# Cross-attention, top-2 mixture of experts, second cross-attention and FFN, 32 sequences

A Trainium2 kernel in raw Bass, and a series of changes to it. Each change is traced through the code, then its result is given.

The kernel runs a first cross-attention layer over 32 sequences as a software pipeline: in step `n` each engine works on several sequences between `n - 6` and `n + 3`, and `over_steps` or `straight_steps` issues steps -3 to 35. TensorE writes eight PSUM banks, ScalarE and VectorE drain them, GpSimd does part of the normalisation and scatters rows to expert regions, and SyncE moves operands through DRAM. Each stage has its own semaphores: `a` for attention, `rt` for routing, `b` for the experts, and `mix`, `c` and `d` for what follows. Most waits name a count per sequence, group or tile, so a buffer is reused only once its readers have raised theirs. Weights for the later stages are loaded in pieces during the first layer, on counters such as `ld_ffn` and `ld_kv`.

## The inputs

The reference program's inputs, by name, type and shape:

~~~text
x: float32 [32, 128, 128]
ctx_1024: float32 [32, 128, 128]
mask_BxS2_bf1: bool [32, 128]
mask_BxS_ik0: int32 [32, 128]
L0_xattn_Wq: float32 [128, 128]
L0_xattn_bq: float32 [128]
L0_xattn_Wk: float32 [128, 128]
L0_xattn_bk: float32 [128]
L0_xattn_Wv: float32 [128, 128]
L0_xattn_bv: float32 [128]
L0_xattn_Wo: float32 [128, 128]
L0_xattn_bo: float32 [128]
L0_ffn_w_gate: float32 [128, 8]
L0_ffn_w1: float32 [8, 128, 512]
L0_ffn_w2: float32 [8, 512, 128]
L1_xattn_Wq: float32 [128, 1024]
L1_xattn_Wkv: float32 [128, 2048]
L1_xattn_Wout: float32 [1024, 128]
L1_xattn_bout: float32 [128]
L1_ffn_w1: float32 [128, 512]
L1_ffn_b1: float32 [512]
L1_ffn_w2: float32 [512, 128]
L1_ffn_b2: float32 [128]
~~~

## The kernel

This version passes the check below. Parts that the changes do not touch are left out, as marked.

~~~python
import concourse.bass as bass
from concourse import mybir
from contextlib import ExitStack
FP32 = mybir.dt.float32
FP32R = mybir.dt.float32r
BF16 = mybir.dt.bfloat16
U8 = mybir.dt.uint8
U32 = mybir.dt.uint32
I32 = mybir.dt.int32
ALU = mybir.AluOpType
ACT = mybir.ActivationFunctionType
AXX = mybir.AxisListType.X
NB = 32
P = 128
NH = 16
G = 4
NU = NH // G
DH0 = P // NH
DH1 = 64
INNER = NH * DH1
PAIRS = INNER // P
NE = 8
HC = 4
REPS = 4
TILE = 2 * P
REGION = NB * P + TILE
MAX_TILES = 2 * NB * P // TILE + NE
EPS = 1e-5
KEYS_A = 5
KEYS_AHEAD = 12
FILL0 = 1e8
FILL1 = 1e6
PAIR_ROWS = 4 * 2 * DH0
ROWS = PAIR_ROWS + 3
KEY_LOADS = 3
# ... lines 36 to 44 left out
def over_steps(engine, step, first, last, ahead, behind=2, between=None, every=3):
    loop_start = (behind + 1) // 2
    loop_end = (NB - 1 - ahead) // 2
    for n in range(first, 2 * loop_start):
        step(n, n % 2)
    cuts = list(range(loop_start, loop_end, every)) + [loop_end] if between else [loop_start, loop_end]
    for k, (low, high) in enumerate(zip(cuts, cuts[1:])):
        if between:
            between(k)
        with engine.Fori(low, high) as i:
            step(i * 2, 0)
            step(i * 2 + 1, 1)
    if between:
        between(len(cuts) - 1)
    for n in range(2 * loop_end, last + 1):
        step(n, n % 2)
def straight_steps(step, first, last, ahead, behind, between=None, every=3):
    loop_start, loop_end = (behind + 1) // 2, (NB - 1 - ahead) // 2
    cuts = {2 * c: k for k, c in enumerate(list(range(loop_start, loop_end, every)) + [loop_end])}
    for n in range(first, last + 1):
        if between and n in cuts:
            between(cuts[n])
        step(n, n % 2)
def exists(m):
    return not isinstance(m, int) or 0 <= m < NB
def loads(m, p):
    return 8 * (m - p) + 16
def is_sequence(k, m):
    return isinstance(m, int) and m == k
def upto(m, each=1, item=0):
    count = each * m + item + 1
    return min(count, each * NB) if isinstance(m, int) else count
def is_first(n):
    return isinstance(n, int) and n == -1
def wait(engine, semaphore, value):
    if isinstance(value, int) and value <= 0:
        return
    engine.wait_ge(semaphore, value)
def build(nc, x, ctx_in, mask_keys, mask_queries, wq0, bq0, wk0, bk0, wv0, bv0, wo0, bo0,
          gate_w, moe_w1, moe_w2, wq1, wkv1, wout1, bout1, ffn_w1, ffn_b1, ffn_w2, ffn_b2, out, c_dram, xs, ys):
    ctx = ExitStack()
    with ctx:
        def sb(name, shape, dt=FP32):
            return ctx.enter_context(nc.sbuf_tensor(name, shape, dt))
        def sem(name):
            return ctx.enter_context(nc.semaphore(name))
        mk_dram = nc.dram_tensor("key_mask_rows", (NB, 3, P), FP32, kind="Internal").ap()
        v_dram = nc.dram_tensor("second_layer_values", (NB, P, INNER), FP32, kind="Internal").ap()
        ctx.enter_context(nc.allow_non_contiguous_dma(reason="small bias and weight layouts"))
        bank = [ctx.enter_context(nc.psum_tensor(f"bank{i}", [P, 512], FP32)) for i in range(8)]
        S_BANK, T_BANK = bank[0:2], bank[2:4]
        Y_BANK = (bank[4], bank[5], bank[6], bank[4])
        M_BANK, M2_BANK = bank[7], bank[5]
        O_BANK = bank[4][:, 3 * P:4 * P]
        FILL_BANK = bank[6]
# ... lines 100 to 108 left out
        X = sb("X", [P, NB, P])
# ... lines 110 to 125 left out
        YT = sb("YT", [P, 2, NH, P])
        VZ = YT[:, :, 0:PAIRS, :].rearrange("p a k (m w) -> p a (k m) w", w=DH1)
# ... lines 128 to 141 left out
        XN = sb("XN", [P, 2, P])
        CX = sb("CX", [P, 2, P])
        XCT = sb("XCT", [P, 2, 2, P])
        QF = sb("QF", [P, 2, NU, P])
        HF = sb("HF", [P, 2, NU, P])
        QC, KC, PARTS = QF[:, 0, 0, :], QF[:, 1, 0, :], HF[:, 0, :, :]
        wide = sb("wide", [P, 2 * 2 * PAIRS, P])
        XK = wide[:, 0:2, :]
        V_OUT = wide[:, PAIRS:2 * PAIRS, :].rearrange("p k s -> p (k s)")
        V1 = wide[:, 0:2 * PAIRS, :].rearrange("p (a k) s -> p a (k s)", a=2).rearrange("p a (h d) -> p a h d", h=NH)
        OT = wide[:, 2 * PAIRS:, :].rearrange("p (a k) s -> p a k s", a=2)
        OT0 = sb("OT0", [P, 2, P])
        RTS = sb("RTS", [P, P])
        RB = sb("RB", [P, P])
# ... lines 156 to 158 left out
        PR = sb("PR", [P, NU, G * P])
        PTC = w1[:, 0:NU, :]
        PT0 = [YT[:, g // 2, PAIRS + 4 * (g % 2):PAIRS + 4 * (g % 2) + 4, :].rearrange("p j s -> p (j s)") for g in range(NU)]
        XND = sb("XND", [P, P])
        XDT = sb("XDT", [P, P])
        H = sb("H", [P, 2, HC, P])
# ... lines 165 to 183 left out
        XL, XT, YB = (PR[:, k, 0:TILE].rearrange("p (h s) -> p h s", h=2) for k in range(3))
        gidx = sb("gidx", [P, 2, 2], U32)
        with ExitStack() as first_layer:
            KBD = first_layer.enter_context(nc.sbuf_tensor("KBD", [P, 2, PAIRS, 2, P], FP32R))
            QS = first_layer.enter_context(nc.sbuf_tensor("QS", [P, 2, PAIRS, P], FP32R))
        KEYS = sb("KEYS", [P, KEYS_A + 1, PAIRS, P])
        GY = QF[:, 0, :, :].rearrange("p (a i) s -> p a i s", a=2)
# ... lines 191 to 202 left out
        def wait_apart(engine, *counts):
            counts = [(s, v if isinstance(v, int) else engine.to_reg(v)) for s, v in counts]
            if not all(isinstance(v, int) for _, v in counts):
                engine.wait_ge(const_ready, 1)
            for s, v in counts:
                wait(engine, s, v)
        def names(prefix, words):
            return {w: sem(f"{prefix}_{w}") for w in words.split()}
# ... lines 211 to 222 left out
        def norm_dve_stats(dve, s, prev_x, m, p):
            if prev_x is not None:
                wait(dve, prev_x, m + 1)
            nc.vector.bn_stats(stats[:, p, :], X[:, m, :]).then_inc(s["stat"], 1)
            wait_apart(dve, (s["stat"], m + 1), (s["rstd"], m - 1))
            nc.vector.bn_aggr(mv[:, p, :], stats[:, p, :]).then_inc(s["var"], 1)
        def norm_pool(pool, s, m, p):
            p = 2 if s is d or s is rt else p
            wait_apart(pool, (s["var"], m + 1))
            nc.gpsimd.tensor_scalar(veps[:, p, :], mv[:, p, 1:2], EPS, None, ALU.add).then_inc(s["veps"], 1)
            wait(pool, s["veps"], m + 1)
            wait(pool, s["xn"], m if s is d or s is rt else m - 1)
            nc.gpsimd.tensor_tensor(rstd[:, p, :], veps[:, p, :], expo[:], ALU.pow).then_inc(s["rstd"], 1)
        def norm_dve_apply(dve, s, m, p):
            wait(dve, s["rstd"], m + 1)
            wait(dve, s["tr"], m - 1)
            nc.vector.tensor_scalar(XN[:, p, :], X[:, m, :], mv[:, p, 0:1], rstd[:, p, :],
                                    ALU.subtract, ALU.mult).then_inc(s["xn"], 1)
        def norm_alone_stats(dve, s, prev, m):
            wait_apart(dve, (prev, m + 1))
            nc.vector.bn_stats(stats[:, 2, :], X[:, bass.ds(m, 1), :].rearrange("p o d -> p (o d)")).then_inc(s["stat"], 1)
            wait_apart(dve, (s["stat"], m + 1), (s["rstd"], m))
            nc.vector.bn_aggr(mv[:, 2, :], stats[:, 2, :]).then_inc(s["var"], 1)
        def norm_alone_apply(dve, s, m):
            wait(dve, s["rstd"], m + 1)
            wait(dve, s["tr"], m)
            if s is rt:
                wait(dve, s["kept"], m)
            nc.vector.tensor_scalar(XND[:], X[:, bass.ds(m, 1), :].rearrange("p o d -> p (o d)"), mv[:, 2, 0:1],
                                    rstd[:, 2, :], ALU.subtract, ALU.mult).then_inc(s["xn"], 1)
        def load_ctx(sp, s, m, p):
            wait(sp, s["tr"], m - 1)
            sp.dma_start(CX[:, p, :], ctx_in[m]).then_inc(s[f"ctx{p}"], 16)
        def zero_last_tile(engine, e):
            fill = engine.value_load(fill_row[0:1, e:e + 1], min_val=e * REGION, max_val=e * REGION + NB * P)
            engine.dma_start(xs[bass.ds(fill, TILE), :].rearrange("(k p) d -> p k d", p=P),
                             zero[:].unsqueeze(1).broadcast_to([P, 2, P])).then_inc(ld_zero if e == 0 else rt["zeroed"], 16)
        def scale_pool(pool, s, m, p, g):
            wait(pool, s["rd"], NU * m + g + 1)
            unit = PR[:, g, :].rearrange("p (j k) -> p j k", j=G)
            nc.gpsimd.tensor_tensor(unit, unit, rden[:, p, G * g:G * g + G].unsqueeze(2).broadcast_to([P, G, P]),
                                    ALU.mult).then_inc(s["nm"], 1)
        def diagonal(p):
            first = VZ[:, p, 0:1, 0:DH0]
            return bass.AP(first.tensor, first.offset, [first.ap[0], [2 * DH1 + DH0, PAIRS], [DH1, 2], [1, DH0]])
        CTX_A, CTX_B = (t[:].bitcast(FP32).rearrange("p (k d) -> p k d", d=P) for t in (mk3, mk_bc))
        CT = H[:].rearrange("p a c s -> p (a c) s")
        def early(m):
            return isinstance(m, int) and m < KEYS_AHEAD
        def key_slot(m):
            if m < KEYS_A:
                return KEYS[:, m, :, :]
            if m < 9:
                return w2[:, 2 * (m - 5):2 * (m - 5) + 2, :, :].rearrange("p e c d -> p (e c) d")
            if m < 11:
                return w1[:, 2 * (m - 7):2 * (m - 7) + 2, :].rearrange("p e (c d) -> p (e c) d", d=P)
            return KEYS[:, KEYS_A, :, :]
        def spread(m_parity, operand):
            base = 2 * 4 * P * m_parity + 4 * P * operand
            return ys[base:base + 4 * P, :]
        @block.sync
        def _(sp):
            sp.dma_start(X[:, 0:2, :], x_v[:, 0:2, :]).then_inc(ld_x0, 16)
            for src, i in ((wq0, 0), (wk0, 1)):
                sp.dma_start(nat0[:, i, :], src).then_inc(ld_w0, 16)
            def early_loads(n):
                if n == -3:
                    for i, src in enumerate((bq0, bk0)):
                        sp.dma_start(bqk[:, i:i + 1], src.unsqueeze(1)).then_inc(ld_bqk, 16)
                    sp.dma_start(mk_bc[:, 0:4 * P], flat_mask[0:4 * P].partition_broadcast(P)).then_inc(ld_mask, 16)
                    sp.dma_start(mk3[0:3 * NB, 0:P], mask_keys.unsqueeze(0).broadcast_to([3, NB, P])).then_inc(ld_mask, 16)
                    for src, i in ((wv0, 2), (wo0, 3)):
                        sp.dma_start(nat0[:, i, :], src).then_inc(ld_w2, 16)
                    sp.dma_start(wv1[:], wkv1[:, INNER:]).then_inc(ld_kv, 16)
                    sp.dma_start(gw[:], gate_w).then_inc(ld_gate, 16)
                if n == -2:
                    sp.wait_ge(mk_made, 1)
                    sp.dma_start(mk_dram.rearrange("m r s -> r m s"), mk_rows[0:3 * NB, :]).then_inc(mk_stored, 16)
                if n == -1:
                    sp.dma_start(mk_bc[:, 4 * P:12 * P], flat_mask[4 * P:12 * P].partition_broadcast(P)).then_inc(ld_mk, 16)
                    sp.dma_start(mq_i[:], mask_queries).then_inc(ld_mk, 16)
                if n == 0:
                    sp.dma_start(X[:, 8:14, :], x_v[:, 8:14, :]).then_inc(ld_x2, 16)
                if n == 1:
                    sp.dma_start(X[:, 14:20, :], x_v[:, 14:20, :]).then_inc(ld_x2, 16)
                if n == 2:
                    sp.dma_start(mk_bc[:, 12 * P:], flat_mask[12 * P:].partition_broadcast(P)).then_inc(ld_x3, 16)
                if n == 3:
                    sp.dma_start(X[:, 20:26, :], x_v[:, 20:26, :]).then_inc(ld_x3, 16)
            piece = [None]
            def late_loads(k):
                piece[0] = k
                if k == 0:
                    sp.dma_start(X[:, 26:, :], x_v[:, 26:, :]).then_inc(ld_x3, 16)
                if k == 2:
                    for i, src in enumerate((bout1, ffn_b2)):
                        sp.dma_start(out_bias[:, i, :], src.partition_broadcast(P)).then_inc(ld_ffn, 16)
                    sp.wait_ge(mk_made, 1)
                    sp.dma_start(CTX_A[:, 0:KEYS_A, :], ctx_in[0:KEYS_A].rearrange("b s d -> s b d")).then_inc(ld_kv, 16)
                    sp.dma_start(fb1[:], ffn_b1.rearrange("(c p) -> p c", p=P)).then_inc(ld_ffn, 16)
            def load_piece(n):
                k = piece[0]
                if k in (0, 2):
                    e = bass.ds(n - (4 if k == 0 else 8), 1)
                    sp.dma_start(w1[:, e, :], moe_w1[e].rearrange("e d h -> d e h")).then_inc(ld_ffn, 16)
                if k in (1, 3):
                    e = bass.ds(n - (8 if k == 1 else 12), 1)
                    sp.dma_start(w2[:, e, :, :].rearrange("p e c d -> p (e c) d"),
                                 moe_w2[e].rearrange("e (c p) d -> p (e c) d", p=P)).then_inc(ld_ffn, 16)
                if k in (4, 5):
                    rows = bass.ds(n * TILE + 2 * NB * P - 20 * TILE, TILE)
                    sp.dma_start(ys[rows, :].rearrange("(k p) d -> p k d", p=P),
                                 zero[:].unsqueeze(1).broadcast_to([P, 2, P])).then_inc(rt["padded"], 16)
                if k == 4:
                    columns = bass.ds(n * 256 - 20 * 256, 256)
                    for i, src in enumerate((wq1, wkv1)):
                        sp.dma_start(wqk1[:, i, columns], src[:, columns]).then_inc(ld_w1, 16)
                if k == 5:
                    columns, chunk = bass.ds(n * P - 24 * P, P), bass.ds(n - 24, 1)
                    pair = bass.ds(n * 2 - 48, 2)
                    sp.dma_start(wout[:, pair, :], wout1.rearrange("(c p) d -> p c d", p=P)[:, pair, :]).then_inc(ld_w1, 16)
                    sp.dma_start(f1[:, columns], ffn_w1[:, columns]).then_inc(ld_ffn, 16)
                    sp.dma_start(f2[:, chunk, :], ffn_w2.rearrange("(c p) d -> p c d", p=P)[:, chunk, :]).then_inc(ld_ffn, 16)
            def move_bias_rows():
                sp.wait_ge(rows_zeroed, 1)
                sp.wait_ge(parts_ready, 1)
                for r in range(3):
                    sp.dma_start(brow[r:r + 1, :, :], brow_b[0:1, :, r, :]).then_inc(rows_moved, 16)
            def step0(n, p):
                q = 1 - p
                starting = isinstance(n, int) and n < 0
                if exists(n + 3) and not (starting and n == -1):
                    load_ctx(sp, a, n + 3, q)
                if isinstance(n, int) and n != -1:
                    early_loads(n)
                if exists(n + 1):
                    if isinstance(n, int) and n + 1 < 2:
                        sp.wait_ge(bd_zeroed, n + 2)
                    if is_sequence(0, n + 1):
                        sp.wait_ge(mk_stored, 16)
                    wait_apart(sp, (a["kw"], 16 * (n + 2)), (a["s"], NU * (n)))
                    for j in range(2):
                        rows = spread(q, 1).rearrange("(k j x) s -> j x k s", k=PAIRS, j=2)[j]
# ... lines 366 to 369 left out
                    sp.dma_start(QS[0:PAIR_ROWS, q, :, :].bitcast(FP32),
                                 spread(q, 0).rearrange("(k x) s -> x k s", k=PAIRS)).then_inc(a["qs"], 16)
                if starting and n == -1:
                    load_ctx(sp, a, 2, q)
# ... lines 374 to 379 left out
                    wait_apart(sp, (a["pjv"], 2 * (n + 2)))
                    sp.dma_start(v_dram[n + 1], V_OUT).then_inc(a["vst"], 16)
                if exists(n + 2):
                    wait_apart(sp, (a["ql"], n + 3), (a["qs"], 16 * (n + 1)))
                    for o in range(2):
                        sp.dma_start(spread(p, 0).rearrange("(c o i) s -> o c i s", o=2, i=2)[o],
                                     PARTS[:, 2 + o, :].unsqueeze(1).broadcast_to([P, 2, P])).then_inc(a["qw"], 16)
                if not isinstance(n, int):
                    load_piece(n)
                if starting and n == -1:
                    early_loads(n)
            over_steps(sp, step0, -3, NB + 3, 3, 4, late_loads, 2)
            sp.wait_ge(a["kc"], NB)
            sp.dma_start(CTX_B[:, 0:KEYS_AHEAD - KEYS_A, :],
                         ctx_in[KEYS_A:KEYS_AHEAD].rearrange("b s d -> s b d")).then_inc(ld_gate, 16)
            sp.wait_ge(rows_zeroed, 2)
            sp.wait_ge(rt["counts"], 1)
            zero_last_tile(sp, 0)
            sp.wait_ge(rt["tiles"], 1)
            first = sp.value_load(tile_start[0:1, 0:1], min_val=0, max_val=MAX_TILES)
            for e in range(NE):
# ... lines 401 to 408 left out
                with sp.Fori(first, last) as t:
                    row = nc.s_assert_within(t * TILE + shift, e * REGION, e * REGION + NB * P)
                    wait_apart(sp, (b["tr"], t))
                    sp.dma_start(XL, xs[bass.ds(row, TILE), :].rearrange("(p h) d -> p h d", h=2)).then_inc(b["xl"], 16)
                first = last
            total = first
            wait_apart(sp, (b["tr"], total))
            sp.dma_start(XL, xs[0:TILE, :].rearrange("(p h) d -> p h d", h=2)).then_inc(b["xl"], 16)
            wait_apart(sp, (b["xl"], total * 16 + 16))
# ... lines 418 to 432 left out
        def _(pool):
            nc.gpsimd.memset(ident[:], 0.0).then_inc(pool_self, 1)
            nc.gpsimd.memset(expo[:], -0.5)
            pool.wait_ge(pool_self, 1)
            nc.gpsimd.affine_select(out=ident[:], in_=ident[:], compare_op=ALU.not_equal, fill=1.0, base=0,
                                    pattern=[[-1, P]], channel_multiplier=1).then_inc(const_ready, 1)
            nc.gpsimd.memset(ones3[:], 1.0)
            nc.gpsimd.memset(brow[:], 0.0).then_inc(rows_zeroed, 1)
            flat_kbd = KBD[:].rearrange("p a k j s -> p a (k j s)").bitcast(FP32)
            nc.gpsimd.memset(flat_kbd[:, 0, :], 0.0).then_inc(bd_zeroed, 1)
            def late_constants(n):
                if n == -3:
                    pool.wait_ge(a["xn"], 1)
                    nc.gpsimd.memset(flat_kbd[:, 1, :], 0.0).then_inc(bd_zeroed, 1)
                if n == -2:
                    nc.gpsimd.memset(zero[:], 0.0).then_inc(rows_zeroed, 1)
                    nc.gpsimd.iota(iota_e[:], [[1, NE]], base=0, channel_multiplier=0, allow_small_or_imprecise_dtypes=True)
                    nc.gpsimd.iota(iota_t[:], [[TILE, NB - 1]], base=TILE, channel_multiplier=0, allow_small_or_imprecise_dtypes=True)
                    nc.gpsimd.memset(onesb[:], 1.0)
                    nc.gpsimd.memset(upper[:], 1.0).then_inc(pool_self, 1)
                    nc.gpsimd.iota(next_row[:], [[REGION, NE]], base=0, channel_multiplier=0, allow_small_or_imprecise_dtypes=True)
                    nc.gpsimd.iota(region[:], [[REGION, NE]], base=0, channel_multiplier=0, allow_small_or_imprecise_dtypes=True)
                    pool.wait_ge(pool_self, 2)
                    nc.gpsimd.affine_select(out=upper[:], in_=upper[:], compare_op=ALU.is_gt, fill=0.0, base=0,
                                            pattern=[[1, P]], channel_multiplier=-1).then_inc(rows_zeroed, 1)
            def keep_rows(m, p):
                if exists(m):
                    wait_apart(pool, (rt["xn"], m + 1), *([(rt[f"sc{p}"], 2 * loads(m - 2, p))] if exists(m - 2) else []))
                    nc.gpsimd.tensor_copy(XK[:, p, :], XND[:]).then_inc(rt["kept"], 1)
            def scatter_rows(m, p):
                if exists(m):
                    for k in range(2):
                        wait_apart(pool, (rt["placed"], m + 1), (rt["kept"], m + 1))
                        nc.gpsimd.indirect_dma_start(xs, bass.IndirectOffsetOnAxis(scat_idx[:, p, k:k + 1], 0), XK[:, p, :],
                                                     None).then_inc(rt[f"sc{p}"], 16)
                    nc.gpsimd.tensor_copy(slot_f[:, :, bass.ds(m, 1)], scat_idx[:, p, :].unsqueeze(2)).then_inc(rt["slots"], 1)
            def step0(n, p):
                q = 1 - p
                if exists(n - 1):
                    wait_apart(pool, (a["rd"], n), (a["rt"], n - 1))
                    nc.gpsimd.tensor_copy(RB[:].rearrange("p (t k d) -> p k t d", t=2, k=PAIRS),
                                          rden[:, q, :].rearrange("p (k t) -> p k t", k=PAIRS).unsqueeze(3)
                                          .broadcast_to([P, PAIRS, 2, DH0])).then_inc(a["rb"], 1)
                if exists(n - 2):
                    norm_pool(pool, rt, n - 2, p)
                if exists(n + 3):
                    norm_pool(pool, a, n + 3, q)
                if isinstance(n, int):
                    late_constants(n)
                if not is_sequence(NB + 2, n):
                    keep_rows(n - 3, q)
                    scatter_rows(n - 4, p)
                else:
                    scatter_rows(n - 4, p)
                    keep_rows(n - 3, q)
            over_steps(pool, step0, -3, NB + 3, 3, 4)
            pool.wait_ge(rows_zeroed, 2)
            pool.wait_ge(rt["counts"], 1)
            for e in range(1, NE):
                zero_last_tile(pool, e)
            pool.wait_ge(rt["tiles"], 1)
            total = pool.value_load(tile_start[0:1, NE:NE + 1], min_val=NE, max_val=MAX_TILES)
            pool.wait_ge(rt["padded"], 8 * 16)
            with pool.Fori(0, total) as t:
                wait_apart(pool, (b["yc0"], t + 1), (b["yc1"], t + 1))
                pool.dma_start(ys[bass.ds(t * TILE, TILE), :].rearrange("(p h) d -> p h d", h=2), YB).then_inc(b["st"], 16)
            pool.wait_ge(rt["final"], 1)
            pool.wait_ge(ld_ffn, 27 * 16)
            wait_apart(pool, (b["st"], total * 16))
            def step1(n, p):
# ... lines 503 to 505 left out
                if exists(n - 3):
                    wait_apart(pool, (d["xn"], n - 2))
                    xrow = X[:, bass.ds(n - 3, 1), :].rearrange("p o d -> p (o d)")
                    nc.gpsimd.tensor_tensor(xrow, xrow, out_bias[:, 1, :], ALU.add).then_inc(d["bias"], 1)
                if exists(n + 3):
                    wait_apart(pool, (mix["done"], n + 2))
                    nc.gpsimd.tensor_copy(gidx[:, q, :].unsqueeze(2), slot[:, :, bass.ds(n + 3, 1)]).then_inc(mix["idx"], 1)
                    wait_apart(pool, (mix["idx"], n + 4))
                    for i in range(2):
# ... lines 515 to 531 left out
        def _(act):
# ... lines 533 to 535 left out
            def read_xct(s, m, p, both, free_sem, free_count):
                M_BANK = M2_BANK if s is a else bank[7]
                act.wait_ge(s["tr"], m + 1)
                wait(act, free_sem, free_count)
                k = 2 if both else 1
                nc.scalar.activation(XCT[:, p, 0:k, :], M_BANK[:, 0:k * P].rearrange("p (k s) -> p k s", k=k),
                                     ACT.Copy).then_inc(s["xct"], 1)
            def exponentials(s, m, p, g):
                if s is a:
                    wait_apart(act, (s["mx"], NU * m + g + 1), (s["t"], NU * (m - 1) + g + 1))
                else:
                    act.wait_ge(s["mx"], NU * m + g + 1)
                for j in range(G):
                    h = G * g + j
                    scored = (S_BANK[g % 2] if s is a else PR[:, g, :])[:, j * P:(j + 1) * P]
                    last = nc.scalar.activation(PR[:, g, j * P:(j + 1) * P], scored, ACT.Exp,
                                                bias=nmx[:, p, h:h + 1], accum_out=den[:, p, h:h + 1])
                last.then_inc(s["e"], 1)
            def fill_rows(m, g):
                wait_apart(act, (c["s"], NU * m + g + 1), (c["t"], NU * (m - 1) + g + 1))
                nc.scalar.activation(PR[:, g, :], S_BANK[g % 2][:], ACT.Identity,
                                     bias=fill_q[:, bass.ds(m, 1)]).then_inc(c["sh"], 1)
            def read_PT(s, m, g):
                act.wait_ge(s["t"], NU * m + g + 1)
                wait(act, s["pv"], NU * (m - 1) + g + 1)
                nc.scalar.activation(PTC[:, g, :] if s is c else PT0[g], T_BANK[g % 2][:], ACT.Copy).then_inc(s["pt1"], 1)
            def read_v_half(m, half):
                act.wait_ge(a["pj"], 2 * m + half + 1)
                if half == 0:
                    wait_apart(act, (a["vst"], 16 * m))
                nc.scalar.activation(V_OUT[:, 512 * half:512 * half + 512], bank[6][:], ACT.Copy).then_inc(a["pjv"], 1)
            def step0(n, p):
                q = 1 - p
# ... lines 569 to 571 left out
                    exponentials(a, n, p, 0)
                if exists(n + 1):
                    read_v_half(n + 1, 0)
                if exists(n):
                    exponentials(a, n, p, 1)
                if exists(n - 1):
                    read_PT(a, n - 1, 3)
                if exists(n + 1):
                    read_v_half(n + 1, 1)
                if exists(n - 1):
                    act.wait_ge(a["rt"], n)
                    wait(act, a["oN"], n - 1)
                    nc.scalar.activation(RTS[:], M2_BANK[:, 2 * P:3 * P], ACT.Copy).then_inc(a["rts"], 1)
                if exists(n):
                    exponentials(a, n, p, 2)
                if exists(n + 2):
                    act.wait_ge(a["qc"], n + 3)
                    wait(act, a["qw"], 32 * (n + 2))
                    nc.scalar.activation(PARTS[:, 2, :].bitcast(FP32R), QC, ACT.Copy).then_inc(a["qh"], 1)
                if exists(n):
                    exponentials(a, n, p, 3)
                    read_PT(a, n, 1)
                if exists(n + 1):
                    act.wait_ge(a["v0"], n + 2)
                    wait(act, a["pv"], NU * (n))
                    nc.scalar.activation(diagonal(q), bank[4][:, 2 * P:3 * P].rearrange("p (k t d) -> p k t d", k=PAIRS, t=2),
                                         ACT.Copy).then_inc(a["vc"], 1)
            over_steps(act, step0, -3, NB + 3, 3, 4)
            def read_keys(m, half):
                act.wait_ge(kg["k"], 2 * m + half + 1)
                out = (bank[6], bank[1])[half] if m < KEYS_A else bank[half]
                nc.scalar.activation(key_slot(m)[:, 4 * half:4 * half + 4, :].rearrange("p c s -> p (c s)"), out[:],
                                     ACT.Copy).then_inc(kg["kc"], 1)
            def read_contexts(group, others, first_bank, fifth):
                act.wait_ge(set_pe, group + 3)
                nc.scalar.activation(CT[:, 0:4, :].rearrange("p c s -> p (c s)"), first_bank[:], ACT.Copy)
                nc.scalar.activation(CT[:, 4:4 + others, :].rearrange("p c s -> p (c s)"), fifth[:, 0:others * P],
                                     ACT.Copy).then_inc(set_copy, 1)
            read_contexts(0, KEYS_A - 4, bank[0], bank[6])
            for m in range(3):
                read_keys(m, 0)
                read_keys(m, 1)
            act.wait_ge(ld_w1, 12 * 16)
            nc.scalar.activation(wqk1[:, 0, :], wqk1[:, 0, :], ACT.Copy, scale=float(DH1) ** -0.5).then_inc(wq_scaled, 1)
            act.wait_ge(wo_strips, 2)
            nc.scalar.activation(fill_q[:], bank[0][:, 0:NB], ACT.Copy).then_inc(parts_ready, 1)
            read_keys(3, 0)
            read_keys(3, 1)
# ... lines 620 to 636 left out
                def read_heads(m, p, half):
                    act.wait_ge(c["pv"], NU * m + 2 * half + 2)
                    wait(act, c["o"], m - 1)
                    nc.scalar.activation(OT[:, p, 4 * half:4 * half + 4, :].rearrange("p c s -> p (c s)"), bank[5 + half][:],
                                         ACT.Copy).then_inc(c["oT"], 1)
# ... lines 642 to 666 left out
        def _(dve):
            chain = [0]
            def link(ins):
                chain[0] += 1
                ins.then_inc(dve_self, 1)
                dve.wait_ge(dve_self, chain[0])
# ... lines 673 to 684 left out
            def late_inputs(k):
                if k == 1:
                    dve.wait_ge(ld_x3, 48)
            def weights_and_masks(n):
                if n == -3:
                    dve.wait_ge(ld_x0, 16)
                if n == -2:
                    dve.wait_ge(set_pe, 1)
                    nc.vector.tensor_copy(wqkT[:].rearrange("p i c -> p (i c)"), bank[1][:, 0:2 * P]).then_inc(set_copy, 1)
                    nc.vector.memset(QS[PAIR_ROWS:ROWS, 1, :, :].bitcast(FP32), 1.0)
                    for r in range(3):
                        link(nc.vector.memset(mk_part[r * NB:(r + 1) * NB, :], bf16_parts(FILL0)[r]))
                    dve.wait_ge(ld_bqk, 32)
                    dve.wait_ge(ld_mask, 32)
                    link(nc.vector.tensor_scalar(bqk[:, 0:1], bqk[:, 0:1], float(DH0) ** -0.5, None, ALU.mult))
                    nc.vector.tensor_scalar(mk_rows[0:3 * NB, :], mk3[0:3 * NB, 0:P], -1.0, mk_part[0:3 * NB, 0:1],
                                            ALU.add, ALU.mult).then_inc(mk_made, 1)
                if n == -1:
                    dve.wait_ge(ld_x1, 16)
                if n == 0:
                    dve.wait_ge(set_pe, 2)
                    nc.vector.tensor_copy(wv0T[:], bank[2][:, 0:P])
                    nc.vector.tensor_copy(wo0T[:], bank[2][:, P:2 * P]).then_inc(set_copy, 1)
                    link(nc.vector.memset(VZ[:, 1], 0.0))
                if n == 2:
                    dve.wait_ge(ld_mk, 32)
                    dve.wait_ge(rows_zeroed, 3)
                if n == 3:
                    dve.wait_ge(ld_x2, 32)
                    link(nc.vector.tensor_scalar(mq_f[:, 0, :], mq_i[:], -1.0, 1.0, ALU.mult, ALU.add))
                    nc.vector.tensor_scalar(mq_f[:, 1, :], mq_f[:, 0, :], -FILL1, None, ALU.mult).then_inc(c_ready, 1)
            def row_max(s, m, p, g):
                dve.wait_ge(s["s"] if s is a else s["sh"], NU * m + g + 1)
                scored = S_BANK[g % 2][:] if s is a else PR[:, g, :]
                nc.vector.tensor_reduce(nmx[:, p, G * g:G * g + G], scored.rearrange("p (j k) -> p j k", j=G),
                                        AXX, ALU.max, negate=True).then_inc(s["mx"], 1)
            def sums_reciprocal(s, m, p, g):
                dve.wait_ge(s["e"], NU * m + g + 1)
                nc.vector.reciprocal(rden[:, p, G * g:G * g + G], den[:, p, G * g:G * g + G]).then_inc(s["rd"], 1)
            def read_PT(s, m, g):
                dve.wait_ge(s["t"], NU * m + g + 1)
                wait(dve, s["pv"], NU * (m - 1) + g + 1)
                nc.vector.tensor_copy(PTC[:, g, :] if s is c else PT0[g], T_BANK[g % 2][:]).then_inc(s["pt0"], 1)
            def step0(n, p):
                q = 1 - p
                if isinstance(n, int) and n not in (0, 1, 2):
                    weights_and_masks(n)
                if exists(n - 4):
                    wait(dve, rt["hot"], n - 3)
                    nc.vector.tensor_tensor(chosen[:], hot1[:, 0, :], hot1[:, 1, :], ALU.add).then_inc(rt["chosen"], 1)
                if exists(n + 1):
                    dve.wait_ge(a["qh"], n + 2)
                    wait(dve, a["qw"], 32 * (n + 1))
                    nc.vector.tensor_tensor(PARTS[:, 3, :].bitcast(FP32R), QC, PARTS[:, 2, :], ALU.subtract).then_inc(a["ql"], 1)
                if isinstance(n, int) and n == -1:
                    bias_rows()
                if isinstance(n, int) and n in (0, 1, 2):
                    weights_and_masks(n)
                if exists(n - 3):
                    dve.wait_ge(rt["tr"], n - 2)
                    wait(dve, rt["lg"], n - 3)
                    nc.vector.tensor_copy(XDT[:], M_BANK[:, 0:P]).then_inc(rt["xct"], 1)
                if exists(n + 3):
                    norm_dve_stats(dve, a, None, n + 3, q)
                if exists(n - 2):
                    dve.wait_ge(a["o"], n - 1)
                    xrow = X[:, bass.ds(n - 2, 1), :].rearrange("p o d -> p (o d)")
                    nc.vector.tensor_tensor(xrow, M2_BANK[:, 0:P], xrow, ALU.add).then_inc(a["x"], 1)
                if exists(n - 1):
                    dve.wait_ge(a["e"], NU * (n))
# ... lines 755 to 768 left out
                if exists(n - 4):
                    nc.vector.tensor_tensor(picked[:], hot1[:], place[:].unsqueeze(1).broadcast_to([P, 2, NE]),
                                            ALU.mult).then_inc(rt["picked"], 1)
                    wait(dve, rt["picked"], n - 3)
                    if exists(n - 6):
# ... lines 774 to 780 left out
                if exists(n + 2):
                    dve.wait_ge(a["kq"], n + 3)
                    nc.vector.scalar_tensor_tensor(KC, bank[4][:, 0:P], bqk[:, 1:2], mk_bc[:, bass.ds((n + 2) * P, P)],
                                                   ALU.add, ALU.mult).then_inc(a["kc"], 1)
                    dve.wait_ge(a["kc"], n + 3)
                    wait(dve, a["kw"], 16 * (n + 2))
                    nc.vector.tensor_copy(PARTS[:, 0, :].bitcast(FP32R), KC).then_inc(a["kh"], 1)
                    dve.wait_ge(a["kh"], n + 3)
                    nc.vector.tensor_tensor(PARTS[:, 1, :].bitcast(FP32R), KC, PARTS[:, 0, :], ALU.subtract).then_inc(a["kl"], 1)
                    dve.wait_ge(a["kq"], n + 3)
                    wait(dve, a["qh"], n + 2)
                    nc.vector.tensor_scalar(QC, bank[4][:, P:2 * P], float(DH0) ** -0.5, bqk[:, 0:1],
                                            ALU.mult, ALU.add).then_inc(a["qc"], 1)
                if exists(n):
                    row_max(a, n, p, 2)
                if exists(n - 3):
                    wait_apart(dve, (rt["top8"], n - 2))
                    nc.vector.max_index(top_e[:, n - 3, :], top_v[:, n - 3, :], M_BANK[:, 0:NE]).then_inc(rt["lgc"], 1)
                if exists(n - 2):
                    norm_alone_apply(dve, rt, n - 2)
                if exists(n - 3):
                    wait(dve, rt["lgc"], n - 2)
                    nc.vector.tensor_tensor(hot1[:], iota_e[:].unsqueeze(1).broadcast_to([P, 2, NE]),
                                            top_e[:, n - 3, 0:2].unsqueeze(2).broadcast_to([P, 2, NE]),
                                            ALU.is_equal).then_inc(rt["hot"], 1)
                if exists(n):
                    row_max(a, n, p, 3)
                    read_PT(a, n, 0)
                if exists(n + 3):
                    norm_dve_apply(dve, a, n + 3, q)
                if exists(n - 1):
                    dve.wait_ge(a["pv"], NU * (n))
                    dve.wait_ge(a["rts"], n)
                    wait(dve, a["o"], n - 2)
                    nc.vector.tensor_tensor(OT0[:, q, :], O_BANK, RTS[:], ALU.mult).then_inc(a["oN"], 1)
            straight_steps(step0, -3, NB + 3, 3, 4, late_inputs)
            dve.wait_ge(rt["slots"], NB)
# ... lines 818 to 820 left out
            nc.vector.tensor_copy(fill_row[:], next_row[:]).then_inc(rt["counts"], 1)
            nc.vector.tensor_tensor(gap[:], top_v[:, :, 1], top_v[:, :, 0], ALU.subtract).then_inc(rt["counts"], 1)
            link(nc.vector.tensor_tensor(place[:], next_row[:], region[:], ALU.subtract))
            span = route[3].rearrange("p n e -> p e n")[:, :, 0:NB - 1]
# ... lines 825 to 862 left out
                def read_y(m, p, g):
                    dve.wait_ge(c["y"], NU * m + g + 1)
                    wait(dve, c["s"], NU * (m - 1))
                    nc.vector.tensor_copy(YT[:, p, G * g:G * g + G, :].rearrange("p h s -> p (h s)"),
                                          Y_BANK[g][:]).then_inc(c["yc"], 3 if g == 2 and early(m) else 1)
                def add_experts(m, p, i, done):
                    xrow = X[:, bass.ds(m, 1), :].rearrange("p o d -> p (o d)")
                    nc.vector.scalar_tensor_tensor(xrow, GY[:, p, i, :], gate[:, i, bass.ds(m, 1)], xrow,
                                                   ALU.mult, ALU.add).then_inc(mix[done], 1)
# ... lines 872 to 935 left out
        def _(pe):
# ... lines 937 to 953 left out
            def transpose_in(s, m, p, both, m_free=None, m_count=0):
                M_BANK = M2_BANK if s is a else bank[7]
# ... lines 956 to 964 left out
            def transpose_unit(s, m, g):
                wait(pe, s["e"] if s is a else s["nm"], NU * m + g + 1)
                wait(pe, s[f"pt{g % 2}"], 2 * m + g // 2)
                for j in range(G):
                    last = nc.tensor.transpose(T_BANK[g % 2][:, j * P:(j + 1) * P], PR[:, g, j * P:(j + 1) * P], ident[:])
                last.then_inc(s["t"], 1)
            def turn_contexts(group, contexts, first_bank, other_bank):
                pe.wait_ge(ld_kv if group == 0 else ld_gate, 32)
                count = KEYS_A if group == 0 else KEYS_AHEAD - KEYS_A
                for i in range(count):
                    turned = nc.tensor.transpose((first_bank[:, i * P:(i + 1) * P] if i < 4 else other_bank[:, (i - 4) * P:(i - 3) * P]),
                                                 contexts[:, i, :], ident[:])
                turned.then_inc(set_pe, 1)
# ... lines 978 to 1001 left out
                def values(m, p):
                    for h in range(NH):
                        g, j = h // G, h % G
                        last = mm(O_BANK[DH1 * (j % 2):DH1 * (j % 2) + DH1, :], VZ[:, p, h, :], PT0[g][:, j * P:(j + 1) * P],
                                  start=(h < 2), stop=(h >= NH - 2))
                        if j == G - 1:
                            last.then_inc(a["pv"], 1)
# ... lines 1009 to 1123 left out
            def load_starts(k):
                if k == 0:
                    pe.wait_ge(rt["tiles"], 1)
                for e in range(k, k + 2 if k == NE - 1 else k + 1):
                    starts.append(pe.value_load(tile_start[0:1, e:e + 1], min_val=0, max_val=MAX_TILES))
# ... lines 1129 to 1140 left out
            def transpose_tile(t):
                pe.wait_ge(b["xl"], t * 16 + 16)
                for k in range(2):
                    last = nc.tensor.transpose(bank[2][:, k * P:(k + 1) * P], XL[:, k, :], ident[:])
                last.then_inc(b["tr"], 1)
# ... lines 1146 to 1172 left out
                def project_y(m, p, g):
                    for j in range(G):
                        chunk = G * (g % 2) + j
                        last = mm(Y_BANK[g][:, j * P:(j + 1) * P], wqk1[:, 1 - g // 2, chunk * P:(chunk + 1) * P],
                                  XCT[:, p, 1 - g // 2, :], start=True, stop=True)
                    last.then_inc(c["y"], 3 if g == 2 and early(m) else 1)
# ... lines 1179 to 1304 left out
_INS = ["x", "ctx_1024", "mask_BxS2_bf1", "mask_BxS_ik0", "L0_xattn_Wq", "L0_xattn_bq", "L0_xattn_Wk", "L0_xattn_bk",
        "L0_xattn_Wv", "L0_xattn_bv", "L0_xattn_Wo", "L0_xattn_bo", "L0_ffn_w_gate", "L0_ffn_w1", "L0_ffn_w2",
        "L1_xattn_Wq", "L1_xattn_Wkv", "L1_xattn_Wout", "L1_xattn_bout", "L1_ffn_w1", "L1_ffn_b1", "L1_ffn_w2", "L1_ffn_b2"]
def kernel(**inputs):
# ... lines 1309 to 1313 left out
    for name in _INS:
        a = _np.ascontiguousarray(inputs[name])
        arrays[f"in_{name}_dram"] = a
        args.append(nc.dram_tensor(f"in_{name}_dram", a.shape, mybir.dt.from_np(a.dtype), kind="ExternalInput").ap())
    args.append(nc.dram_tensor("out_0_dram", (NB, P, P), FP32, kind="ExternalOutput").ap())
    args.append(nc.dram_tensor("query_mask_parts", (NB, 3, P), BF16, kind="Internal").ap())
    for name, rows in (("expert_inputs", NE * REGION), ("expert_outputs", MAX_TILES * TILE)):
        args.append(nc.dram_tensor(name, (rows, P), FP32, kind="Internal").ap())
# ... lines 1322 to 1325 left out
~~~

## The check

Each version is built for the chip and then run in the instruction-level simulator with its race detector on. The run must end, and the outputs must be finite and agree with the reference within bounds. A version can fail by a data race (a PSUM bank conflict among them), a semaphore race, a deadlock, NaN or inf, wrong values, a read of memory that it has not written, or a refusal by the build. The simulator fills memory that was never written with NaN and refuses most reads of bytes that still belong to an earlier tile.

## Change 1, to the kernel above

~~~diff
--- before.py
+++ after.py
@@ -796,13 +796,15 @@
                 if exists(n - 3):
                     wait_apart(dve, (rt["top8"], n - 2))
                     nc.vector.max_index(top_e[:, n - 3, :], top_v[:, n - 3, :], M_BANK[:, 0:NE]).then_inc(rt["lgc"], 1)
-                if exists(n - 2):
-                    norm_alone_apply(dve, rt, n - 2)
                 if exists(n - 3):
                     wait(dve, rt["lgc"], n - 2)
                     nc.vector.tensor_tensor(hot1[:], iota_e[:].unsqueeze(1).broadcast_to([P, 2, NE]),
                                             top_e[:, n - 3, 0:2].unsqueeze(2).broadcast_to([P, 2, NE]),
                                             ALU.is_equal).then_inc(rt["hot"], 1)
+                if exists(n - 1):
+                    dve.wait_ge(a["rt"], n)
+                    wait(dve, a["oN"], n - 1)
+                    nc.vector.tensor_copy(RTS[:], M2_BANK[:, 2 * P:3 * P]).then_inc(a["rts"], 1)
                 if exists(n):
                     row_max(a, n, p, 3)
                     read_PT(a, n, 0)
~~~

The change removes the call `norm_alone_apply(dve, rt, n - 2)` from VectorE's `step0` and adds there a copy of `M2_BANK[:, 2 * P:3 * P]` into `RTS` that increments `a["rts"]`. Two things are to be checked: whether every sequence's `XND` still has a writer that raises `rt["xn"]`, and whether `RTS` is written once per sequence, so that `a["rts"]` counts sequences.

The removed `norm_alone_apply(dve, rt, n - 2)` wrote `XND` and raised `rt["xn"]` once per sequence. GpSimd's `norm_pool` for `rt` waits for `s["xn"]` at `m`; in step 3, with `m` = 1, it needs 1. Without the call VectorE's `step0` leaves that count at 0, and GpSimd could not pass there.

`M2_BANK` is `bank[5]`. ScalarE still copies `M2_BANK[:, 2 * P:3 * P]` into `RTS` in step 1, behind `act.wait_ge(a["rt"], n)`, and VectorE's new copy waits for the same count of 1. Both waits on `a["oN"]` have value 0 and are dropped. ScalarE's copy stands before `exponentials(a, n, p, 2)`, so it has seen `a["mx"]` only up to group 1, while VectorE's copy follows `row_max(a, n, p, 2)`.

Neither copy is placed before the other. Both read bank 5 on all 128 partitions, which the Trainium skill's page "PSUM — Partial Sum Buffer" calls a collision, reads included. `a["rts"]` also counts two per sequence. This happens in step 1, ahead of the stop in step 3.

Verdict: it fails with a data race.

Result: the version failed with a data race.

~~~text
PsumBankConflict: PSUM bank conflict (core 0): Activation READ(bank5) and the earlier DVE READ(bank5) both use PSUM bank 5, partitions 0-31, and nothing orders them: the earlier instruction is DVE instruction #61 and engine Activation is only synchronized with DVE instructions through #54. Two engines may not access one 2048-byte PSUM bank within the same 32-partition quadrant at the same time, reads included and whether or not their bytes overlap (here partitions 0-127 on DVE and 0-127 on Activation): the bank is one single-ported RAM per partition and the hardware does not arbitrate. On trn2 the NEFF runs to completion and NRT reports TRAINIUM_NC_ERROR_TYPE_PSUM_COLLISION (NRT_EXEC_COMPLETED_WITH_ERR, code 1004), a colliding read can return corrupted data and a colliding Activation or DVE write is mostly dropped; measured for every pairing of a PE write, an Activation read or write and a DVE read or write in one block, clean across quadrants and across banks. Order the two with a semaphore wait, or put them on different banks. (neuron-cc's scheduler fences such pairs, in a pass concourse does not run; Tile serializes the accesses to each PSUM bank.)
[cut]
~~~

## Change 2, to the kernel above

~~~diff
--- before.py
+++ after.py
@@ -578,10 +578,6 @@
                     read_PT(a, n - 1, 3)
                 if exists(n + 1):
                     read_v_half(n + 1, 1)
-                if exists(n - 1):
-                    act.wait_ge(a["rt"], n)
-                    wait(act, a["oN"], n - 1)
-                    nc.scalar.activation(RTS[:], M2_BANK[:, 2 * P:3 * P], ACT.Copy).then_inc(a["rts"], 1)
                 if exists(n):
                     exponentials(a, n, p, 2)
                 if exists(n + 2):
@@ -590,13 +586,9 @@
                     nc.scalar.activation(PARTS[:, 2, :].bitcast(FP32R), QC, ACT.Copy).then_inc(a["qh"], 1)
                 if exists(n):
                     exponentials(a, n, p, 3)
-                    read_PT(a, n, 1)
-                if exists(n + 1):
-                    act.wait_ge(a["v0"], n + 2)
-                    wait(act, a["pv"], NU * (n))
-                    nc.scalar.activation(diagonal(q), bank[4][:, 2 * P:3 * P].rearrange("p (k t d) -> p k t d", k=PAIRS, t=2),
-                                         ACT.Copy).then_inc(a["vc"], 1)
-            over_steps(act, step0, -3, NB + 3, 3, 4)
+                if exists(n + 3):
+                    read_xct(a, n + 3, q, True, a["pj"], 2 * (n + 2))
+            straight_steps(step0, -3, NB + 3, 3, 4)
             def read_keys(m, half):
                 act.wait_ge(kg["k"], 2 * m + half + 1)
                 out = (bank[6], bank[1])[half] if m < KEYS_A else bank[half]
@@ -729,6 +721,8 @@
                 q = 1 - p
                 if isinstance(n, int) and n not in (0, 1, 2):
                     weights_and_masks(n)
+                if exists(n):
+                    row_max(a, n, p, 0)
                 if exists(n - 4):
                     wait(dve, rt["hot"], n - 3)
                     nc.vector.tensor_tensor(chosen[:], hot1[:, 0, :], hot1[:, 1, :], ALU.add).then_inc(rt["chosen"], 1)
~~~

The change removes ScalarE's `RTS` copy, `read_PT(a, n, 1)` and `diagonal(q)` copy, adds a `read_xct` call there, unrolls its loop, and adds `row_max(a, n, p, 0)` on VectorE. Two things are to be checked: whether `a["rts"]`, `a["pt1"]` and `a["vc"]` still reach every count waited for, and whether `read_xct` and `row_max` for group 0 run once per sequence.

The removed copies raised `a["rts"]`, one of two `a["pt1"]` per sequence, and `a["vc"]`. For sequence 0, `transpose_unit` with `g` = 3 waits for `pt1` at 1. The remaining `read_PT(a, n - 1, 3)` would raise it, but waits for `a["t"]` at 4, which that same unit raises. This circle cannot open, and VectorE's `dve.wait_ge(a["rts"], n)` has lost its source too. Both come after sequence 0's exponentials, in step 0 or later.

The kernel passes, so its `a` sequences already receive `XCT`; `read_xct` is the helper whose line `M_BANK = M2_BANK if s is a else bank[7]` serves them. The diff adds a call for sequence `n + 3` and removes none. In step -3 that is sequence 0 with `q` = 0. Each read waits for `s["tr"]` at 1, and the new call's free count is 2 * (-1), which `wait` drops.

Two ScalarE instructions therefore write `XCT[:, 0, 0:2, :]`, and neither waits for `a["xct"]`. The writes, in steps -3 and -2, are unordered, and both come before the circle is reached. The extra `row_max` likewise makes five `a["mx"]` per sequence where `exponentials` counts four.

Verdict: it fails with a data race.

Result: the version failed with a data race.

~~~text
RaceCondition: Single-core race (core 0)
WRITE(XCT) without proper synchronization with prior op WRITE(XCT) which is Activation instruction #4, but this WRITE is only synchronized with Activation instructions through #0.
Prior Instruction I-2794 : ACT Activation wait:S[a_tr]>=1 out=[dt.float32@XCT_set:[[512, 128], [1, 256]]] in=[dt.float32@bank5_set:[[512, 128], [1, 256]], 0, 1, 0] func=ActivationFunctionType.Copy  update:S[a_xct]++1
Current Instruction I-2796 : ACT Activation wait:S[a_tr]>=1 out=[dt.float32@XCT_set:[[512, 128], [1, 256]]] in=[dt.float32@bank5_set:[[512, 128], [1, 256]], 0, 1, 0] func=ActivationFunctionType.Copy  update:S[a_xct]++1
~~~

## Change 3, to the kernel above

~~~diff
--- before.py
+++ after.py
@@ -241,7 +241,7 @@
         def norm_alone_stats(dve, s, prev, m):
             wait_apart(dve, (prev, m + 1))
             nc.vector.bn_stats(stats[:, 2, :], X[:, bass.ds(m, 1), :].rearrange("p o d -> p (o d)")).then_inc(s["stat"], 1)
-            wait_apart(dve, (s["stat"], m + 1), (s["rstd"], m))
+            wait_apart(dve, (s["stat"], m + 1), (s["xn"] if s is rt else s["rstd"], m))
             nc.vector.bn_aggr(mv[:, 2, :], stats[:, 2, :]).then_inc(s["var"], 1)
         def norm_alone_apply(dve, s, m):
             wait(dve, s["rstd"], m + 1)
~~~

The change makes `bn_aggr` in `norm_alone_stats` wait, for `rt`, on `rt["xn"]` reaching `m` where it waited on `rt["rstd"]` reaching `m`. Two things are to be checked: whether the increment that brings `rt["xn"]` to `m` never stands behind this wait, and whether that count implies that every read of the previous sequence's `mv[:, 2, :]`, GpSimd's included, has finished.

The increment that brings `rt["xn"]` to `m` belongs to `norm_alone_apply(dve, rt, n - 2)` of sequence m - 1, on VectorE itself. It reads `mv[:, 2, 0:1]`, which `bn_aggr` of sequence m rewrites. The kernel's values are right, so that apply stands ahead of this `bn_aggr` in VectorE's in-order queue. Its waits are `s["rstd"]` at m and `s["tr"]` and `s["kept"]` at m - 1, all about earlier sequences, and VectorE has passed them before it meets the new wait. What remains is the apply's completion. For m = 0 `wait` drops the value 0.

The bytes of sequence m - 1 have two readers. GpSimd's `norm_pool` reads `mv[:, 2, 1:2]` into `veps`, waits for `s["veps"]` at m, and only then issues the `ALU.pow` that raises `rt["rstd"]` to m. VectorE's apply waits for that count, reads `mv[:, 2, 0:1]` and raises `rt["xn"]` to m. The new count therefore implies the old one and adds VectorE's own read, so `bn_aggr` overwrites bytes that both engines have finished with. The `d` stage keeps `s["rstd"]`.

Verdict: it passes the check.

Result: the version passed the check.

## Change 4, to the kernel above

~~~diff
--- before.py
+++ after.py
@@ -246,8 +246,6 @@
         def norm_alone_apply(dve, s, m):
             wait(dve, s["rstd"], m + 1)
             wait(dve, s["tr"], m)
-            if s is rt:
-                wait(dve, s["kept"], m)
             nc.vector.tensor_scalar(XND[:], X[:, bass.ds(m, 1), :].rearrange("p o d -> p (o d)"), mv[:, 2, 0:1],
                                     rstd[:, 2, :], ALU.subtract, ALU.mult).then_inc(s["xn"], 1)
         def load_ctx(sp, s, m, p):
@@ -314,12 +312,6 @@
                 piece[0] = k
                 if k == 0:
                     sp.dma_start(X[:, 26:, :], x_v[:, 26:, :]).then_inc(ld_x3, 16)
-                if k == 2:
-                    for i, src in enumerate((bout1, ffn_b2)):
-                        sp.dma_start(out_bias[:, i, :], src.partition_broadcast(P)).then_inc(ld_ffn, 16)
-                    sp.wait_ge(mk_made, 1)
-                    sp.dma_start(CTX_A[:, 0:KEYS_A, :], ctx_in[0:KEYS_A].rearrange("b s d -> s b d")).then_inc(ld_kv, 16)
-                    sp.dma_start(fb1[:], ffn_b1.rearrange("(c p) -> p c", p=P)).then_inc(ld_ffn, 16)
             def load_piece(n):
                 k = piece[0]
                 if k in (0, 2):
@@ -353,7 +345,7 @@
                 starting = isinstance(n, int) and n < 0
                 if exists(n + 3) and not (starting and n == -1):
                     load_ctx(sp, a, n + 3, q)
-                if isinstance(n, int) and n != -1:
+                if isinstance(n, int) and n < -1:
                     early_loads(n)
                 if exists(n + 1):
                     if isinstance(n, int) and n + 1 < 2:
@@ -386,8 +378,16 @@
                                      PARTS[:, 2 + o, :].unsqueeze(1).broadcast_to([P, 2, P])).then_inc(a["qw"], 16)
                 if not isinstance(n, int):
                     load_piece(n)
-                if starting and n == -1:
+                if isinstance(n, int) and n >= -1:
                     early_loads(n)
+                if is_sequence(NB - 4, n):
+                    sp.wait_ge(mk_made, 1)
+                    sp.dma_start(CTX_A[:, 0:KEYS_A, :], ctx_in[0:KEYS_A].rearrange("b s d -> s b d")).then_inc(ld_kv, 16)
+                if is_sequence(NB - 3, n):
+                    for i, src in enumerate((bout1, ffn_b2)):
+                        sp.dma_start(out_bias[:, i, :], src.partition_broadcast(P)).then_inc(ld_ffn, 16)
+                if is_sequence(NB - 2, n):
+                    sp.dma_start(fb1[:], ffn_b1.rearrange("(c p) -> p c", p=P)).then_inc(ld_ffn, 16)
             over_steps(sp, step0, -3, NB + 3, 3, 4, late_loads, 2)
             sp.wait_ge(a["kc"], NB)
             sp.dma_start(CTX_B[:, 0:KEYS_AHEAD - KEYS_A, :],
@@ -455,6 +455,9 @@
                     pool.wait_ge(pool_self, 2)
                     nc.gpsimd.affine_select(out=upper[:], in_=upper[:], compare_op=ALU.is_gt, fill=0.0, base=0,
                                             pattern=[[1, P]], channel_multiplier=-1).then_inc(rows_zeroed, 1)
+            def normal_rows(m):
+                wait_apart(pool, (rt["rstd"], m + 1), (rt["tr"], m), (rt["kept"], m))
+                nc.gpsimd.tensor_scalar(XND[:], X[:, m, :], mv[:, 2, 0:1], rstd[:, 2, :], ALU.subtract, ALU.mult).then_inc(rt["xn"], 1)
             def keep_rows(m, p):
                 if exists(m):
                     wait_apart(pool, (rt["xn"], m + 1), *([(rt[f"sc{p}"], 2 * loads(m - 2, p))] if exists(m - 2) else []))
@@ -473,19 +476,18 @@
                     nc.gpsimd.tensor_copy(RB[:].rearrange("p (t k d) -> p k t d", t=2, k=PAIRS),
                                           rden[:, q, :].rearrange("p (k t) -> p k t", k=PAIRS).unsqueeze(3)
                                           .broadcast_to([P, PAIRS, 2, DH0])).then_inc(a["rb"], 1)
+                if not is_sequence(NB + 2, n):
+                    keep_rows(n - 3, q)
                 if exists(n - 2):
                     norm_pool(pool, rt, n - 2, p)
+                    normal_rows(n - 2)
                 if exists(n + 3):
                     norm_pool(pool, a, n + 3, q)
-                if isinstance(n, int):
-                    late_constants(n)
-                if not is_sequence(NB + 2, n):
+                late_constants(n)
+                scatter_rows(n - 4, p)
+                if is_sequence(NB + 2, n):
                     keep_rows(n - 3, q)
-                    scatter_rows(n - 4, p)
-                else:
-                    scatter_rows(n - 4, p)
-                    keep_rows(n - 3, q)
-            over_steps(pool, step0, -3, NB + 3, 3, 4)
+            straight_steps(step0, -3, NB + 3, 3, 4)
             pool.wait_ge(rows_zeroed, 2)
             pool.wait_ge(rt["counts"], 1)
             for e in range(1, NE):
@@ -578,10 +580,6 @@
                     read_PT(a, n - 1, 3)
                 if exists(n + 1):
                     read_v_half(n + 1, 1)
-                if exists(n - 1):
-                    act.wait_ge(a["rt"], n)
-                    wait(act, a["oN"], n - 1)
-                    nc.scalar.activation(RTS[:], M2_BANK[:, 2 * P:3 * P], ACT.Copy).then_inc(a["rts"], 1)
                 if exists(n):
                     exponentials(a, n, p, 2)
                 if exists(n + 2):
@@ -596,7 +594,7 @@
                     wait(act, a["pv"], NU * (n))
                     nc.scalar.activation(diagonal(q), bank[4][:, 2 * P:3 * P].rearrange("p (k t d) -> p k t d", k=PAIRS, t=2),
                                          ACT.Copy).then_inc(a["vc"], 1)
-            over_steps(act, step0, -3, NB + 3, 3, 4)
+            straight_steps(step0, -3, NB + 3, 3, 4)
             def read_keys(m, half):
                 act.wait_ge(kg["k"], 2 * m + half + 1)
                 out = (bank[6], bank[1])[half] if m < KEYS_A else bank[half]
@@ -796,13 +794,15 @@
                 if exists(n - 3):
                     wait_apart(dve, (rt["top8"], n - 2))
                     nc.vector.max_index(top_e[:, n - 3, :], top_v[:, n - 3, :], M_BANK[:, 0:NE]).then_inc(rt["lgc"], 1)
-                if exists(n - 2):
-                    norm_alone_apply(dve, rt, n - 2)
                 if exists(n - 3):
                     wait(dve, rt["lgc"], n - 2)
                     nc.vector.tensor_tensor(hot1[:], iota_e[:].unsqueeze(1).broadcast_to([P, 2, NE]),
                                             top_e[:, n - 3, 0:2].unsqueeze(2).broadcast_to([P, 2, NE]),
                                             ALU.is_equal).then_inc(rt["hot"], 1)
+                if exists(n - 1):
+                    dve.wait_ge(a["rt"], n)
+                    wait(dve, a["oN"], n - 1)
+                    nc.vector.tensor_copy(RTS[:], M2_BANK[:, 2 * P:3 * P]).then_inc(a["rts"], 1)
                 if exists(n):
                     row_max(a, n, p, 3)
                     read_PT(a, n, 0)
~~~

The change moves the `rt` normalisation into `XND` to GpSimd as `normal_rows`, moves the `RTS` copy to VectorE, reorders GpSimd's steps, unrolls two loops and issues several loads later. Two things are to be checked: whether `bn_aggr` overwrites `mv[:, 2, :]` only after `normal_rows` has read it, and whether the waits of `normal_rows` on `rt["tr"]` and `rt["kept"]` can always be met.

GpSimd's `normal_rows` for sequence m - 1 reads `mv[:, 2, 0:1]` once `rt["rstd"]` is m, the count for which `bn_aggr` of sequence m also waits. That wait alone does not cover the read. VectorE's step m + 2, however, has `dve.wait_ge(rt["tr"], n - 2)`, a count of m, ahead of the add that raises `a["x"]` and completes the row of `X` that `bn_stats` reads. The m-th `rt["tr"]` is a transpose of the `XND` that `normal_rows` of m - 1 wrote. The read has finished before `bn_aggr` of m is issued.

In step n, `normal_rows(n - 2)` needs `rt["kept"]` at n - 2. `keep_rows(n - 3, q)` now stands above it and needs `rt["xn"]` from step n - 1 and the scatters of sequence n - 5, which GpSimd issued in step n - 1. In step 34 the late `keep_rows` has no `normal_rows` to serve, because sequence 32 does not exist. `rt["tr"]` at n - 2 is the count VectorE awaited before that add, and `norm_pool` just above waits for `rt["var"]` at n - 1, raised after it. Both counts are met. `RTS` keeps one copy per sequence, now on VectorE.

Verdict: it passes the check.

Result: the version passed the check.

## Change 5, on top of change 4

~~~diff
--- before.py
+++ after.py
@@ -241,7 +241,7 @@
         def norm_alone_stats(dve, s, prev, m):
             wait_apart(dve, (prev, m + 1))
             nc.vector.bn_stats(stats[:, 2, :], X[:, bass.ds(m, 1), :].rearrange("p o d -> p (o d)")).then_inc(s["stat"], 1)
-            wait_apart(dve, (s["stat"], m + 1), (s["rstd"], m))
+            wait_apart(dve, (s["stat"], m + 1), (s["xn"] if s is rt else s["rstd"], m))
             nc.vector.bn_aggr(mv[:, 2, :], stats[:, 2, :]).then_inc(s["var"], 1)
         def norm_alone_apply(dve, s, m):
             wait(dve, s["rstd"], m + 1)
~~~

The change makes `bn_aggr` in `norm_alone_stats` wait, for `rt`, on `rt["xn"]` where it waited on `rt["rstd"]`, with the same count `m`. Two things are to be checked: whether GpSimd's `normal_rows` can bring `rt["xn"]` to `m` without needing anything behind this wait, and whether that count covers every read of the previous sequence's `mv[:, 2, :]`.

GpSimd's `normal_rows` for sequence m - 1 runs in its step m + 1 and raises `rt["xn"]` to m. It needs `rt["rstd"]` at m, from `norm_pool` directly above it, which rests on `bn_aggr` of m - 1. It needs `rt["kept"]` at m - 1, from `keep_rows(n - 3, q)` higher in the same step. It needs `rt["tr"]` at m - 1, the count VectorE itself awaits in step m + 1 at `dve.wait_ge(rt["tr"], n - 2)`. The new wait stands with sequence m's statistics in VectorE's step m + 2, behind the add to row m of `X`. All three needs lie ahead of it, and for m = 0 the value 0 is dropped.

Sequence m - 1's `mv[:, 2, :]` is read twice on GpSimd. `norm_pool` reads `mv[:, 2, 1:2]` into `veps`, waits for `s["veps"]` at m and raises `rt["rstd"]` to m with `ALU.pow`. `normal_rows` waits for that count, reads `mv[:, 2, 0:1]` and raises `rt["xn"]` to m on completion. The count m therefore follows both reads, and `bn_aggr` may overwrite the bytes.

Verdict: it passes the check.

Result: the version passed the check.

## Change 6, on top of change 5

~~~diff
--- before.py
+++ after.py
@@ -312,6 +312,12 @@
                 piece[0] = k
                 if k == 0:
                     sp.dma_start(X[:, 26:, :], x_v[:, 26:, :]).then_inc(ld_x3, 16)
+                if k == 2:
+                    for i, src in enumerate((bout1, ffn_b2)):
+                        sp.dma_start(out_bias[:, i, :], src.partition_broadcast(P)).then_inc(ld_ffn, 16)
+                    sp.wait_ge(mk_made, 1)
+                    sp.dma_start(CTX_A[:, 0:KEYS_A, :], ctx_in[0:KEYS_A].rearrange("b s d -> s b d")).then_inc(ld_kv, 16)
+                    sp.dma_start(fb1[:], ffn_b1.rearrange("(c p) -> p c", p=P)).then_inc(ld_ffn, 16)
             def load_piece(n):
                 k = piece[0]
                 if k in (0, 2):
~~~

The change adds to `late_loads`, at `k == 2`, loads of `out_bias`, `CTX_A` and `fb1`, while the loads of these buffers in SyncE's `step0` stay. Two things are to be checked: whether `ld_kv` at 32 and `ld_ffn` at `27 * 16` mean that every counted load has landed, and whether each write of `CTX_A` is ordered against the transposes that read it.

`ld_kv` now counts `wv1` and `CTX_A` twice, 48 against the awaited 32. `ld_ffn` counts 8 `w1`, 8 `w2`, 4 `f1` and 4 `f2` pieces, four `out_bias` loads and two of `fb1`: 30 * 16 against `27 * 16`. Neither count covers the copies of steps 28 to 30. By the Trainium skill's page "DMA: Bandwidth & Descriptors", an increment lands only after every earlier write from its SDMA engine, and 64 or 128 rows use all 16 engines. GpSimd reaches its `ld_ffn` wait after `b["yc0"]`, for tiles made from `XL` loads that SyncE issues after step 30, so those copies have landed.

The first `CTX_A` write is issued before step 12 and the second in step 28; between them SyncE issues `QS` loads and waits on `a["qs"]`, which orders this pair and those of `out_bias` and `fb1`. The transposes fill `bank[0]`, which is `S_BANK[0]`, and ScalarE's `read_contexts` drains it behind the exponentials of sequence 31. They follow that sequence's scores, which use the `QS` load of step 30, at `a["qs"]` 512. That count lies behind both `CTX_A` writes.

Verdict: it passes the check.

Result: the version passed the check.

## Change 7, on top of change 5

~~~diff
--- before.py
+++ after.py
@@ -345,7 +345,7 @@
                 starting = isinstance(n, int) and n < 0
                 if exists(n + 3) and not (starting and n == -1):
                     load_ctx(sp, a, n + 3, q)
-                if isinstance(n, int) and n < -1:
+                if isinstance(n, int) and n != -1:
                     early_loads(n)
                 if exists(n + 1):
                     if isinstance(n, int) and n + 1 < 2:
~~~

The change widens the condition of the first `early_loads(n)` call in SyncE's `step0` from `n < -1` to `n != -1`, leaving the later call for `n >= -1`. Two things are to be checked: whether `ld_x2` at 32 and `ld_x3` at 48 mean that all the pieces they guard have landed, and whether every DMA into `X` is ordered before VectorE's accesses to those rows.

For `n` from 0 to 3 both calls of `early_loads(n)` now run. `X[:, 8:14, :]` and `X[:, 14:20, :]` each go out twice, so `ld_x2` collects 64 while VectorE waits for 32, which the two copies of rows 8 to 13 can supply alone. `ld_x3` collects 80 against 48. These counts no longer vouch for their pieces, but they are first used in VectorE's step 3.

SyncE meets the other place in step 0. It issues `X[:, 8:14, :]` near the head of the step and again at its end. Between them the printed lines wait on `bd_zeroed`, `a["kw"]`, `a["pjv"]`, `a["ql"]` and `a["qs"]`; the wait on `a["s"]` has value 0 and is dropped. `a["qs"]` at 16 belongs to the `QS` load of step -1, issued before the first copy, and `ld_x2` is not among them.

By the Trainium skill's page "DMA: Bandwidth & Descriptors", two DMAs on one queue are not ordered in their writes without a wait for the first one's completion. The two writes of the same rows of `X` therefore race. Both carry equal bytes, so this pair alone would not harm a chip; the weakened counts could.

Verdict: it fails with a data race.

Result: the version failed with a data race.

~~~text
RaceCondition: Single-core race (core 0)
WRITE(X) without proper synchronization with prior op WRITE(X) that updates ld_x2 to 16, but this WRITE only waited on ld_x2 >= 0. Both are SDMA packets (numbered per (queue, engine) ring, over the whole run, in the order their producers registered them): prior is packets on HWDGE queue of SP (qSPDynamicHW) engines 0,1,2,3,4,5,6,7,8,9,10,11,12,13,14,15 (#32 on engine 0); current is packets on HWDGE queue of SP (qSPDynamicHW) engines 0,1,2,3,4,5,6,7,8,9,10,11,12,13,14,15 (#41 on engine 0): same ring (engine 0), but no packet from #32 up to (not including) #41 carries DMB or WB, and a bit on the [cut]
[cut]
~~~
